# A change to a kernel

A Trainium2 kernel in Tile. Each change is traced through the code before it is run; then its result is given, and at the end why.

## The inputs

The reference program's inputs, by name, type and shape:

~~~text
x: float32 [8192, 32]
src: int32 [262144]
dst: int32 [262144]
edge_attr_32: float32 [262144, 32]
edge_attr_4: float32 [262144, 4]
edge_type_64: int32 [262144]
edge_weight: float32 [262144]
L0_gnn_weight: float32 [64, 32, 32]
L3_gnn_W1: float32 [32, 64]
L3_gnn_b1: float32 [64]
L3_gnn_W2: float32 [64, 256]
L3_gnn_b2: float32 [256]
L3_gnn_si_w0: float32 [8, 8]
L3_gnn_si_w1: float32 [8, 8]
~~~

## The kernel

This version passes the check below. Parts that the changes do not touch are left out, as marked.

~~~python
from contextlib import ExitStack
import numpy as np
import concourse.bacc as bacc
import concourse.bass as bass
import concourse.tile as tile
from concourse import mybir
from concourse._compat import with_exitstack
from concourse.bass_utils import run_bass_kernel_spmd
from concourse.masks import make_identity
FP = mybir.dt.float32
BF = mybir.dt.bfloat16
I32 = mybir.dt.int32
AF = mybir.ActivationFunctionType
OP = mybir.AluOpType
AX = mybir.AxisListType
PSUM = bass.MemoryType.PSUM
DRAM = bass.MemoryType.DRAM
P = 128
N = 8192
E = 262144
D = 32
R = 64
NB = N // P
# ... lines 24 to 27 left out
TT = E // P
GT = 8
GG = TT // GT
WS = N // GG
WT = 32
LC = 8
NC = E // P
TG = 4
# ... lines 36 to 44 left out
BC = 16
CH = 64
CC = 512
NCC = P * D // CC
def ready(c):
    return min(GG, 4 * (LC * (c + 1) - 1) + 5)
# ... lines 51 to 53 left out
def plan():
# ... lines 55 to 62 left out
    for g in range(GG):
# ... lines 64 to 66 left out
        while due >= 1:
            if job is None:
# ... lines 69 to 82 left out
    if job is not None:
        out[-1][4] = True
    return out
class Flow:
# ... lines 87 to 89 left out
    def after(self, *marks):
        for sem, n in filter(None, marks):
            if self.seen.get(id(sem), 0) < n:
                self.e.wait_ge(sem, n)
                self.seen[id(sem)] = n
        return self.e
    def mark(self, ins):
        ins.then_inc(self.sem, 1)
        self.n += 1
        self.seen_self = self.n
        return (self.sem, self.n)
# ... lines 101 to 107 left out
    def mark(self):
        return (self.sem, self.n)
MS = 64
# ... lines 111 to 116 left out
WIN = 48
# ... lines 118 to 121 left out
def in_order(ctx: ExitStack, tc, x, a, w0, w1, b1, w2, si, keep):
# ... lines 123 to 136 left out
    for name, dt in (("src", I32), ("row", I32), ("rel", FP)):
# ... lines 138 to 140 left out
    sb("iota_s", [P, P])
# ... lines 142 to 145 left out
    sb("small", [P, 8])
    sb("lnf", [P, 3, LC * D])
    sb("lns", [P, 4, LC])
    sb("arena", [P, AW])
    m["bank"] = pool.tile([P, 8, 512], FP, name="bank")
    res = keep.tile([P, NB, D], FP, name="x_a")
    m["x_a"] = res
# ... lines 153 to 156 left out
def raw_layers(tc, x, a, w0, w1, b1, w2, si, m, bad):
    nc = tc.nc
    PE, V, A, G, S = (Flow(tc, e, n) for e, n in ((nc.tensor, "pe"), (nc.vector, "dve"), (nc.scalar, "act"),
                                                  (nc.gpsimd, "pool"), (nc.sync, "sp")))
    bank, arena = m["bank"], m["arena"]
    x_a, x_b, src, row, rel = (m[k] for k in ("x_a", "x_b", "src", "row", "rel"))
    ident, shift, stack, small = (m[k] for k in ("ident", "shift", "stack", "small"))
    iota_s = m["iota_s"]
    ytab, xtab, hist, cmat = (m[k] for k in ("ytab", "xtab", "hist", "cmat"))
    amat = [m["amat0"], m["amat1"]]
    class Carve:
        def __init__(self, at=0):
            self.at = at
        def __call__(self, *shape, dt=FP, parts=P):
            n = int(np.prod(shape))
            words = n // {BF: 2, U8: 4}.get(dt, 1)
# ... lines 173 to 188 left out
    def own(f, ins):
        mk = f.mark(ins)
        f.after(mk)
        return mk
# ... lines 193 to 207 left out
    oh = cut(4, GT // 2, P, 2, dt=BF)
    xp = cut(4, GT, 3, D, dt=BF)
    win = cut(WIN, D)
# ... lines 211 to 216 left out
    nxt = cut(TT, dt=I32)
# ... lines 218 to 236 left out
    iota = bank[:, 7, 0:P]
# ... lines 238 to 240 left out
    dsti = rel.bitcast(I32)
# ... lines 242 to 246 left out
    nxt_in = load(A, "ld_nxt", nxt, a["nxt"])
# ... lines 248 to 252 left out
    g2 = G.mark(G.e.iota(base, pattern=[[WS, GG], [0, GT]], base=-WS, channel_multiplier=0))
    g0 = G.mark(G.e.iota(iota_s, pattern=[[1, P]], base=0, channel_multiplier=0,
# ... lines 255 to 263 left out
    own(G, G.e.affine_select(out=mask, in_=mask, compare_op=OP.is_ge, fill=0.0, base=0,
                             pattern=[[0, 16], [-8, 16]], channel_multiplier=1))
    g4 = G.mark(G.e.affine_select(out=mask, in_=mask, compare_op=OP.is_ge, fill=0.0, base=7,
                                  pattern=[[0, 16], [8, 16]], channel_multiplier=-1))
    nm = G.mark(G.e.iota(node, pattern=[[1, 64]], base=0, channel_multiplier=64,
                         allow_small_or_imprecise_dtypes=True))
    eps, ok = small[:, 0:1], small[:, 2:6]
    V.e.memset(eps, EPS)
    V.e.memset(small[:, 1:2], 1.0)
    V.after(g0)
    V.e.tensor_copy(m["iota_b"], iota_s[:, 0:16])
    pair = m["pair"]
    own(V, V.e.tensor_copy(pair, iota_s[:, :, None].to_broadcast([P, P, 2])))
    V.e.tensor_copy(iota, pair.rearrange("p c r -> p (c r)").bitcast(FP))
# ... lines 278 to 281 left out
    own(V, V.e.memset(small[:, 6:8], 0.0))
    begun = {}
    def beginnings():
        bf, xi = base.rearrange("p g t -> p (g t)"), x_a.rearrange("p d f -> p (d f)").bitcast(I32)
        V.after(dst_in, g2)
        own(V, V.e.tensor_tensor(bf, dsti, bf, op=OP.subtract))
        own(V, V.e.tensor_scalar(xi, bf, 15, None, op0=OP.bitwise_and))
        own(V, V.e.tensor_copy(lo_b.rearrange("p (n t g) -> p n t g", t=GT, g=16),
                               xi.rearrange("p (n g t) -> p n t g", t=GT, g=16)))
        own(V, V.e.tensor_scalar(xi, bf, 4, None, op0=OP.arith_shift_right))
# ... lines 292 to 294 left out
        own(V, V.e.tensor_tensor(nxt, dsti, nxt, op=OP.is_gt))
        V.e.tensor_reduce(ok[:, 2:3], nxt, AX.X, OP.max)
        own(V, V.e.tensor_copy(rel, bf))
# ... lines 298 to 313 left out
        for k in range(8):
# ... lines 315 to 323 left out
            cm = own(V, V.e.tensor_reduce(c16[:, 2 * k:2 * k + 2, :], ev, AX.X, OP.add))
            yield
        S.after(cm)
        hm = h_ld.add(S.e.dma_start(hist[2:GG + 2].rearrange("(s g) h c -> (g h) s c", s=16), c16))
        yield
        S.after(hm)
# ... lines 330 to 350 left out
        own(V, V.e.tensor_copy(small[:, 7:8], bank[:, 6, 0:1]))
        own(V, V.e.tensor_scalar(idx, pre[:, 1 - f, :], small[:, 7:8], None, op0=OP.add))
# ... lines 353 to 366 left out
        own(V, V.e.tensor_reduce(ok[:, 3:4], pre[:, f, :], AX.X, OP.max))
        V.e.tensor_reduce(ok[:, 0:1], rel, AX.X, OP.max)
        own(V, V.e.tensor_reduce(ok[:, 1:2], rel, AX.X, OP.min))
# ... lines 370 to 372 left out
        om = V.mark(V.e.tensor_scalar(ok[:, 3:4], ok[:, 3:4], float(MS), ok[:, 2:3], op0=OP.is_gt, op1=OP.max))
# ... lines 374 to 376 left out
        PE.after(om)
        pm = PE.mark(PE.e.matmul(bank[0:1, 6, 8:9], ok[:, 3:4], small[:, 1:2], start=True, stop=True))
# ... lines 379 to 389 left out
    for j in range(NB // 4):
        for c in range(4):
            if busy:
                busy = next(rest, 0) is None
            u = (4 * j + c) % NY
            ld = y_ld[u]
            for h in range(2):
# ... lines 397 to 406 left out
                freed[b] = Q.mark(Q.e.tensor_copy(o, yp) if Q is V else Q.e.activation(o, yp, AF.Copy))
# ... lines 408 to 410 left out
    x_in = load(S, "ld_x", x_a, x.rearrange("(d p) f -> p d f", p=P))
# ... lines 412 to 437 left out
    def normalize(l, c, acc, pm, x_in, x_out, x3=None, more=None):
        ds = slice(c * LC, (c + 1) * LC)
        y, yc, sq = (lnf[:, k].rearrange("p (d f) -> p d f", f=D) for k in range(3))
        V.after(pm, ln_last[0])
        read = own(V, V.e.tensor_add(y, acc.rearrange("p (d f) -> p d f", f=D), x_in[:, ds, :]))
        if more is not None:
            own(V, V.e.tensor_add(y, y, more[:, ds, :]))
        own(V, V.e.tensor_reduce(lns[:, 0], y, AX.X, OP.add))
        own(V, V.e.tensor_scalar(lns[:, 1], lns[:, 0], 1.0 / D, None, op0=OP.mult))
        vm = V.mark(V.e.tensor_sub(yc, y, lns[:, 1, :, None].to_broadcast([P, LC, D])))
        A.after(vm)
        V.after(A.mark(A.e.activation(sq, yc, AF.Square)))
        A.after(V.mark(V.e.tensor_reduce(lns[:, 2], sq, AX.X, OP.add)))
        V.after(A.mark(A.e.activation(lns[:, 0], lns[:, 2], AF.Sqrt, bias=eps, scale=1.0 / D)))
        own(V, V.e.reciprocal(lns[:, 3], lns[:, 0]))
        xo = x_out[:, ds, :]
        ln_last[0] = V.mark(V.e.tensor_tensor(xo, yc, lns[:, 3, :, None].to_broadcast([P, LC, D]), op=OP.mult))
        if x3 is not None:
            r1, r2 = y, sq
            V.after(ln_last[0])
            own(V, V.e.tensor_copy(x3[:, ds, 0:D], xo))
            own(V, V.e.tensor_sub(r1, xo, x3[:, ds, 0:D]))
            own(V, V.e.tensor_copy(x3[:, ds, D:2 * D], r1))
            own(V, V.e.tensor_sub(r2, r1, x3[:, ds, D:2 * D]))
            ln_last[0] = V.mark(V.e.tensor_copy(x3[:, ds, 2 * D:], r2))
        if l == 2:
            S.after(ln_last[0])
            x_st.add(S.e.dma_start(xtab.rearrange("(d p) f -> p d f", p=P)[:, ds, :], xo))
        return read
    def windows(c, acc, free):
        d0 = c * LC
        todo = []
        for j in [0, 1, 2, 3, -2, -1, 4]:
            lo, hi = 0, LC
# ... lines 472 to 477 left out
        nw = win.shape[1] // 4
        wv = win.rearrange("p (d j) f -> p d j f", j=4)
# ... lines 480 to 487 left out
        for n, (j, lo, hi, g0) in enumerate(pieces):
            ins = PE.e.matmul(acc[:, lo * D:hi * D].rearrange("p (d f) -> p d f", f=D),
# ... lines 490 to 497 left out
    def one_hot(o, t, n):
        return V.e.tensor_tensor(o, iota[:, None, :].to_broadcast([P, n, P]),
                                 rel[:, t:t + n, None].to_broadcast([P, n, P]), op=OP.is_equal)
# ... lines 501 to 507 left out
        V.e.tensor_scalar(holdi, srci, 7, None, op0=OP.arith_shift_right)
        own(V, V.e.tensor_tensor(key, key, node[:, :, None].to_broadcast([P, 64, MS]), op=OP.subtract))
        own(V, V.e.tensor_scalar(key, key, 0.0, 1000.0, op0=OP.not_equal, op1=OP.mult))
        own(V, V.e.tensor_scalar(srci, srci, 127, None, op0=OP.bitwise_and))
# ... lines 512 to 536 left out
    def matrices(i):
# ... lines 538 to 550 left out
        for q in range(4):
# ... lines 552 to 555 left out
            for j in range(4):
                for h in range(2):
                    hs_ = slice(64 * h, 64 * h + 64)
# ... lines 559 to 589 left out
    def load1(n, *more):
        c, z = items[n]
        k, before = slot_of(n)
        S.after(stored[8 * c + 6], stored[8 * c + 7], used1.get(before), *more)
        land1[n] = m_ld[k].add(S.e.dma_start(slot1[k], amat[c // 16][c % 16, z, 0:P * 2048].rearrange("(p w) -> p w", w=2048)))
    def pump():
        while loaded[0] < n_in + 5:
# ... lines 597 to 599 left out
            if made < 8 * (c + 1) or (before is not None and before >= 0 and before not in used1):
# ... lines 601 to 604 left out
    def products(n, acc, first, last):
# ... lines 606 to 609 left out
        for s in range(8):
            q = s % 4
            ins = PE.e.matmul(acc[q * D:(q + 1) * D, :].rearrange("p (u h j) -> p u h j", h=2, j=4),
                              x_b[:, 8 * z + s, :], mv[:, s], start=(first and s < 4), stop=(last and s >= 4),
# ... lines 614 to 616 left out
    def take(dest, acc, pm, *free):
        A.after(pm, *free)
        return A.mark(A.e.activation(dest.rearrange("p (u j h) -> p u h j", h=2, j=4),
                                     acc.rearrange("p (u h j) -> p u h j", h=2, j=4), AF.Copy))
# ... lines 621 to 643 left out
    def layer1(g):
        ended = []
        while order1 and order1[0][0] == g:
            _, c, z, first, last, h = order1.pop(0)
            n = n_in - len(order1) - 1
            PE.after(acc_free[0])
            pm = products(n, bank[:, 6, 256 * h:256 * (h + 1)], first, last)
            pump()
            if last:
# ... lines 653 to 668 left out
    def widen(c, ks=range(4)):
# ... lines 670 to 673 left out
        for k in ks:
            o = ring[k].rearrange("p (u r) -> p u r", r=64)
            ms = []
            for e, F in enumerate((V, A)):
                us = slice(SHARE[e], SHARE[e + 1])
                F.after(land[32 + c], ring_free[k])
                src_, dst_ = v[:, us, 64 * k:64 * (k + 1)], o[:, us, :]
                ms.append(F.mark(F.e.activation(dst_, src_, AF.Copy) if F is A else F.e.tensor_copy(dst_, src_)))
            cast[c].append(ms)
    def early_counts(g):
# ... lines 684 to 689 left out
        elif 4 <= k < 12:
            q, u = (k - 4) // 4, slice((k - 4) % 4 * 32, (k - 4) % 4 * 32 + 32)
# ... lines 692 to 698 left out
    NO = 4
    oh_free = [None] * NO
    agg_free = [freed[0], freed[0]]
    G.after(r0, *y_done)
    V.after(*y_done)
    own(V, V.e.tensor_copy(rel_b, rel))
# ... lines 705 to 707 left out
    done = 0
    per = 4
    AHEAD = 12
# ... lines 711 to 714 left out
    def fetch_rows(g, h, let):
        if g < GG:
            G.after(let)
            gathers(ytab, row, g * GT // WT, g * GT % WT + h * GT // 2, GT // 2)
            if h == 1:
                landed[g] = under_way[-1]
# ... lines 721 to 728 left out
        own(V, V.e.tensor_scalar(pi, xv.bitcast(I32), upper16, None, op0=OP.bitwise_and))
        V.e.tensor_copy(part[0], tf(x_ps))
        taken[k][g % 4] = own(V, V.e.tensor_tensor(r, xv, x_ps, op=OP.subtract))
        own(V, V.e.tensor_scalar(pi, r.bitcast(I32), upper16, None, op0=OP.bitwise_and))
# ... lines 733 to 735 left out
    def bank_out(n):
        V.after(sums_of[per * n + per - 1])
        agg_free[n % 2] = vm = V.mark(V.e.tensor_reduce(
            win[:, per * n % WIN:per * n % WIN + per, :], bank[:, n % 2, 0:per * 3 * D].rearrange("p (g c f) -> p g f c", c=3, f=D),
            AX.X, OP.add))
        return vm
    prev_parts = [None]
    for g in range(AHEAD):
        for h in range(2):
            fetch_rows(g, h, None)
    for g in range(GG + 2):
        if g >= 2 and (g - 2) % per == per - 1:
            vm = bank_out((g - 2) // per)
            while done < NB // LC and ready(done) <= g - 1:
                acc = bank[:, (g - 2) // per % 2, 0:LC * D]
                agg_free[(g - 2) // per % 2] = vm = normalize(0, done, acc, windows(done, acc, (vm,)), x_a, x_b)
                normed[done] = ln_last[0]
                done += 1
        if g >= GG:
            continue
        h, bk, c = g % NO, (g // per) % 2, g % per
# ... lines 757 to 759 left out
        pairs(oh[:, h], P, rel_b[:, g * GT:(g + 1) * GT])
        PE.after(parts(g))
        if c == 0:
            PE.after(agg_free[bk])
        for t in range(GT):
            ins = PE.e.matmul(bank[:, bk, 3 * c * D:3 * (c + 1) * D], oh[:, h, t // 2, :, t % 2],
# ... lines 766 to 768 left out
        fetch_rows(g + AHEAD, 0, sums_of[g])
# ... lines 770 to 775 left out
        fetch_rows(g + AHEAD, 1, now(PE))
        layer1(g)
        if made == CB and soon[0] is None:
            soon[0] = g
        if soon[0] is not None:
# ... lines 781 to 813 left out
    zf = [None, None]
    own_part = [None]
    zx_in = {}
    def self_part(j):
# ... lines 818 to 822 left out
        PE.after(normed2[j // 2], zf[u], own_part[0])
# ... lines 824 to 826 left out
    def self_rest(j):
        xv = x_b[:, 4 * j:4 * j + 4, :].rearrange("p d f -> p (d f)")
        u = j % 2
        PE.after(zx_in[j], zf[1 - u])
        V.after(PE.mark(PE.e.matmul(bank[:, 6, 0:P], zx[:, u], sis, start=True, stop=True)))
        zf[u] = V.mark(V.e.tensor_add(z[:, 4 * j:4 * j + 4, :].rearrange("p d f -> p (d f)"), bank[:, 6, 0:P], xv))
    def turn(l, c, n, am):
        nb = 2 if l == 1 else 4
        o = outs[0] % 2
        d0 = c * nb % LC
# ... lines 837 to 841 left out
        if d0 + nb == LC:
            out_free[o] = normalize(l, c * nb // LC, bank[:, 2 + o, 0:LC * D], pm, x_b if l == 1 else x_a,
                                    x_a if l == 1 else x_b, x3 if l == 1 else None,
                                    y1 if l == 1 else None)
            outs[0] += 1
            if l == 2:
                normed2[c * nb // LC] = ln_last[0]
# ... lines 849 to 859 left out
        if pend:
            turn(*pend)
        pend = (1, c, c, am)
        if c == 0:
            widen(0, [2])
    bring(1, pm)
    turn(*pend)
    ring_free[3] = pm
    widen(0, [3])
    PE.after(ln_last[0])
    lag = []
    self_todo, self_open = [], []
    for c in range(16):
        n = 32 + c
        b = n % 2
        if len(lag) > 1:
            c0 = lag[0][1]
            turn(*lag.pop(0))
            if c0 % 2 == 1:
                self_todo += [c0 - 1, c0]
        for j in self_open:
            self_rest(j)
        self_open = [j for j in self_todo if j < c - 3][:2]
        for j in self_open:
            self_todo.remove(j)
            self_part(j)
        PE.after(sum_bank[b])
        for k in range(4):
            PE.after(*cast[c][k])
            mv = ring[k].rearrange("p (u s j) -> p s u j", s=16, j=4)
            for s4 in range(4):
                for e in range(3):
                    for q in range(4):
                        s = 4 * s4 + q
                        ins = PE.e.matmul(bank[q * D:(q + 1) * D, b, 0:512].rearrange("p (u j) -> p u j", j=4),
                                          x3[:, 16 * k + s, e * D:(e + 1) * D], mv[:, s],
                                          start=(k == 0 and s4 == 0 and e == 0), stop=(k == 3 and s4 == 3 and e == 2),
                                          tile_position=(0, q * D))
            ring_free[k] = pm = PE.mark(ins)
        bring(c + 2)
        widen(c + 1)
        A.after(pm, sum_free[b])
        sum_bank[b] = am = A.mark(A.e.activation(
            sums[:, b, 0:512].rearrange("p (u j h) -> p u h j", h=2, j=4),
            bank[:, b, 0:512].rearrange("p (u h j) -> p u h j", h=2, j=4), AF.Copy))
        lag.append((2, c, n, am))
    for x in lag:
        turn(*x)
        if x[1] % 2 == 1:
            self_todo += [x[1] - 1, x[1]]
    free = [now(PE), now(V), now(A), now(G)]
    for j in self_open:
        self_rest(j)
    for j in self_todo:
        self_part(j)
        self_rest(j)
    cut = Carve()
    xg = cut(4, WT, D)
    win = cut(GG, D)
    taken[:] = [[None] * (WT // TP) for _ in range(4)]
    G.after(*free)
    w1_s = cut(64)
    b1_s = cut(1)
    w2_s = cut(256)
    b2_s = cut(256)
    hs = cut(2, 512)
    ef = cut(3, 2, 512)
    sh = cut(3, WT, 4)
    a0 = cut(2, WT, 16)
    vs = cut(8, 8, 3)
    a1 = cut(8, 8)
    vm = cut(2, WT, 3, 8)
    MW = 344
    NP, NO = 6, 6
    LAG3 = 4
    p = cut(NP, 4, MW)
    pr = cut(2, 4, 64)
    red = cut(2, 4, 8)
    oh = cut(NO, 4, P)
    r1 = cut(24)
# ... lines 940 to 946 stand in the diff
    for h in range(2):
        c_ld.add(S.e.dma_start(b1_s[64 * h:64 * h + 64], b1))
        c_ld.add(S.e.dma_start(w2_s[64 * h:64 * h + 64], w2[0:64, :]))
    c_in = c_ld.add(S.e.dma_start(b2_s, w2[64:65, :].to_broadcast([P, 256])))
    e_ld = [Landing(tc, f"ld_ef{k}") for k in range(3)]
    s_ld = [Landing(tc, f"ld_sh{k}") for k in range(3)]
    ef_free, sh_free = [None] * 3, [None] * 3
    NQ = TT // 4
    G.after(x_st.mark())
    batch = {}
    def fetch(s):
        k = s % 3
        S.after(ef_free[k], sh_free[k])
        e_in = e_ld[k].add(S.e.dma_start(ef[:, k], a["ea32"][:, 2 * s:2 * s + 2, :]))
        s_in = s_ld[k].add(S.e.dma_start(sh[:, k].rearrange("p t c -> p (t c)"),
                                         a["ea4"][:, 4 * s * WT:4 * (s + 1) * WT]))
        batch[s] = dict(e=e_in, s=s_in)
    AHEAD = 8
    rows = {}
    factor = {}
    def fetch_rows(q):
        if q < NQ:
            G.after(quad.get(q - AHEAD, {}).get("w"))
            rows[q // 2] = gathers(xtab, src, q // 8, q % 8 * 4, 4)
    def factors(r):
        k, landed = rows[r]
        s, ts = r // 4, slice(r % 4 * 8, r % 4 * 8 + 8)
        b = batch[s]
        b["xg"] = k
        u = s % 2
        if r % 4 == 0:
            shb = sh[:, s % 3]
            V.after(b["s"])
            V.after(V.mark(V.e.tensor_scalar(shb, shb, ALPHA, None, op0=OP.mult)))
        shv = sh[:, s % 3, ts]
        V.after(landed[-1], factor.get(r - 1))
        xv = xg[:, k, ts]
        v = xv[:, :, 8:].rearrange("p t (i m) -> p t i m", m=3)
        vmk = V.mark(V.e.tensor_tensor(vs, v, shv[:, :, None, 1:4].to_broadcast([P, 8, 8, 3]), op=OP.mult))
        V.e.tensor_tensor(a0[:, u, ts, 0:8], xv[:, :, 0:8], shv[:, :, 0:1].to_broadcast([P, 8, 8]), op=OP.mult)
        V.e.tensor_tensor(vm[:, u, ts].rearrange("p t m i -> p t i m"), v,
                          shv[:, :, None, 0:1].to_broadcast([P, 8, 8, 3]), op=OP.mult)
        V.after(vmk)
        rm = V.mark(V.e.tensor_reduce(a1, vs, AX.X, OP.add))
        V.after(rm)
        factor[r] = V.mark(V.e.tensor_scalar(a0[:, u, ts, 8:16], a1, float(C110), None, op0=OP.mult))
    fetch(0)
    fetch(1)
    fetch(2)
    PE.after(*free)
# ... lines 997 to 1026 stand in the diff
        return PE.e.matmul(bank[:, b, c0:512].rearrange("p (r c) -> p r c", c=256), ident,
                           b2_s[:, None, :].to_broadcast([P, 2 - c0 // 256, 256]), start=(c0 == 0), stop=True,
                           skip_group_check=True)
    def biases(k, wp):
        A.after(w_free[k])
        return A.mark(A.e.activation(wp, b2_s[:, None, :].to_broadcast([P, 4, 256]), AF.Copy))
    for q in range(AHEAD):
        fetch_rows(q)
# ... lines 1035 to 1066 stand in the diff
        V.after(prev)
        if q < NQ:
            V.after(factor[q // 2])
        V.after(quad.get(q - NP, {}).get("a"))
        ins = None
        if 0 <= q - 2 < NQ:
            c = q - 2
            ins = V.e.tensor_tensor(p[:, c % NP, :, 320:344].rearrange("p t (o m) -> p t o m", m=3),
                                    red[:, c % 2, :, :, None].to_broadcast([P, 4, 8, 3]),
                                    sh[:, (c // 8) % 3, (c % 8) * 4:(c % 8) * 4 + 4, None, 1:4].to_broadcast([P, 4, 8, 3]),
                                    op=OP.mult)
# ... lines 1078 to 1089 stand in the diff
                              xg[:, batch[s]["xg"], qs, None, 0:8].to_broadcast([P, 4, 8, 8]), op=OP.mult)
            V.e.tensor_tensor(pq[:, :, 0:128].rearrange("p t (o k) -> p t o k", k=16),
                              wp[:, :, 0:128].rearrange("p t (o k) -> p t o k", k=16),
                              a0[:, u, qs, None, :].to_broadcast([P, 4, 8, 16]), op=OP.mult)
            for mm in range(3):
                ins = V.e.tensor_tensor(pq[:, :, 128 + 64 * mm:192 + 64 * mm].rearrange("p t (o i) -> p t o i", i=8),
                                        wp[:, :, 192:256].rearrange("p t (o i) -> p t o i", i=8),
                                  vm[:, u, qs, mm, None, :].to_broadcast([P, 4, 8, 8]), op=OP.mult)
        if ins is not None:
            d = V.mark(ins)
            if q < NQ + 2:
                quad.setdefault(q, {})["v"] = d
            if q < NQ:
                w_free[k] = d
                if 4 * (q + 1) % TP == 0:
                    taken[batch[s]["xg"]][4 * (q % 8) // TP] = d
            if 0 <= q - 2 < NQ and (q - 2) % 8 == 7:
                s = (q - 2) // 8
                sh_free[s % 3] = d
                if s + 3 < NS:
                    fetch(s + 3)
# ... lines 1111 to 1129 stand in the diff
    nc = tc.nc
    V, A, G, T = nc.vector, nc.scalar, nc.gpsimd, nc.tensor
    dram = ctx.enter_context(tc.tile_pool(name="dram", bufs=1, space=DRAM))
    const = ctx.enter_context(tc.tile_pool(name="const", bufs=1))
    recs = dram.tile([NSLOT, W], FP, name="recs")
    ytab = dram.tile([N * R, D], FP, name="ytab")
    xtabs = [dram.tile([N, D], FP, name=f"xtab{i}") for i in range(3)]
    parts = [dram.tile([NG, P, D], FP, name=f"parts{i}") for i in range(4)]
    ident = const.tile([P, P], FP, name="ident")
    make_identity(nc, ident)
    iota_n = const.tile([P, P], FP, name="iota_n")
    G.iota(iota_n, pattern=[[1, P]], base=0, channel_multiplier=0, allow_small_or_imprecise_dtypes=True)
    iota_p = const.tile([P, 1], FP, name="iota_p")
    G.iota(iota_p, pattern=[[0, 1]], base=0, channel_multiplier=1, allow_small_or_imprecise_dtypes=True)
    eps = const.tile([P, 1], FP, name="eps")
    V.memset(eps, EPS)
    ones_f = const.tile([P, P], FP, name="ones_f")
    V.memset(ones_f, 1.0)
    gsel = const.tile([P, 5, NB], FP, name="gsel")
    with ExitStack() as ph:
        big = ph.enter_context(tc.tile_pool(name="big", bufs=1))
        wk = ph.enter_context(tc.tile_pool(name="wk", bufs=2))
        rp = ph.enter_context(tc.tile_pool(name="rp", bufs=3))
        ps = ph.enter_context(tc.tile_pool(name="ps", bufs=1, space=PSUM))
        dst_i = big.tile([P, NC], I32, name="dst_i")
        nc.sync.dma_start(dst_i, dst.rearrange("(p c) -> p c", p=P))
        src_i = big.tile([P, NC], I32, name="src_i")
        A.dma_start(src_i, src.rearrange("(p c) -> p c", p=P))
        et_i = big.tile([P, NC], I32, name="et_i")
        A.dma_start(et_i, et.rearrange("(p c) -> p c", p=P))
        ew_s = big.tile([P, NC], FP, name="ew_s")
        nc.sync.dma_start(ew_s, ew.rearrange("(p c) -> p c", p=P))
        bk_i = big.tile([P, NC], I32, name="bk_i")
        V.tensor_scalar(bk_i, dst_i, 7, None, op0=OP.arith_shift_right)
        bk = big.tile([P, NC], BF, name="bk")
        V.tensor_copy(bk, bk_i)
        lo_i = big.tile([P, NC], I32, name="lo_i")
        V.tensor_scalar(lo_i, dst_i, 127, None, op0=OP.bitwise_and)
        cnt = big.tile([P, NB], FP, name="cnt")
        for b in range(NB):
            eq = wk.tile([P, NC], BF, name="eq")
            V.tensor_scalar(eq, bk, float(b), None, op0=OP.is_equal, op1=OP.add, accum_out=cnt[:, b:b + 1])
        upper = big.tile([P, P], FP, name="upper")
        V.tensor_scalar(upper, iota_n, iota_p, None, op0=OP.is_gt)
        upper_b = big.tile([P, P], BF, name="upper_b")
        V.tensor_copy(upper_b, upper)
        ones_b = big.tile([P, P], BF, name="ones_b")
        V.memset(ones_b, 1.0)
        def groups_of(shape, n, name):
            i = big.tile(shape, I32, name=name + "_i")
            V.tensor_scalar(i, n, float(GE - 1), None, op0=OP.add)
            j = big.tile(shape, I32, name=name + "_j")
            V.tensor_scalar(j, i, GE.bit_length() - 1, None, op0=OP.arith_shift_right)
            f = big.tile(shape, FP, name=name)
            V.tensor_copy(f, j)
            return f
        nb_ps = ps.tile([NB, P], FP, name="pa")
        T.matmul(nb_ps, cnt, ones_f, start=True, stop=True)
        pg = groups_of([NB, P], nb_ps, "pg")
        gs_ps = ps.tile([P, NB], FP, name="pa")
        T.matmul(gs_ps, pg, upper[:NB, :NB], start=True, stop=True)
        gstart = big.tile([P, NB], FP, name="gstart")
        V.tensor_copy(gstart, gs_ps)
        ge_ps = ps.tile([P, NB], FP, name="pa")
        T.matmul(ge_ps, pg, ident[:NB, :NB], start=True, stop=True)
        gend = big.tile([P, NB], FP, name="gend")
        V.tensor_add(gend, gstart, ge_ps)
        gid = big.tile([P, 5], FP, name="gid")
        G.iota(gid, pattern=[[P, 5]], base=0, channel_multiplier=1, allow_small_or_imprecise_dtypes=True)
        for c in range(5):
            lt = big.tile([P, NB], FP, name="lt")
            V.tensor_scalar(lt, gend, gid[:, c:c + 1], None, op0=OP.is_gt)
            V.scalar_tensor_tensor(gsel[:, c, :], gstart, gid[:, c:c + 1], lt, op0=OP.is_le, op1=OP.mult)
        nn_ps = ps.tile([P, 1], FP, name="pa")
        cnt2 = big.tile([P, NB, 2], FP, name="cnt2")
        V.tensor_copy(cnt2, cnt[:, :, None].to_broadcast([P, NB, 2]))
        T.matmul(nn_ps, cnt2.rearrange("p b h -> p (b h)"), ones_f[:, :1], start=True, stop=True)
        pn = big.tile([P, 2], FP, name="pn")
        V.tensor_copy(pn[:, 1:2], nn_ps)
        pgc = groups_of([P, 1], pn[:, 1:2], "pgc")
        V.tensor_copy(pn[:, 0:1], pgc)
        half = big.tile([P, NB, 2], FP, name="half")
        G.iota(half, pattern=[[2, NB], [0, 2]], base=0, channel_multiplier=0, allow_small_or_imprecise_dtypes=True)
        par_i = big.tile([P, 1], I32, name="par_i")
        G.iota(par_i, pattern=[[0, 1]], base=0, channel_multiplier=1)
        par_j = big.tile([P, 1], I32, name="par_j")
        V.tensor_scalar(par_j, par_i, 1, None, op0=OP.bitwise_and)
# ... lines 1217 to 1236 left out
        V.tensor_scalar(s_(4), s_(3), float(GE), s_(2), op0=OP.mult, op1=OP.add)
# ... lines 1238 to 1241 left out
        G.iota(jv, pattern=[[1, half_ge]], base=0, channel_multiplier=0, allow_small_or_imprecise_dtypes=True)
        V.tensor_scalar(s_(7), par, float(half_ge), None, op0=OP.mult)
        jw = big.tile([P, half_ge], FP, name="jw")
        V.tensor_scalar(jw, jv, s_(7), None, op0=OP.add)
        used = big.tile([P, half_ge], FP, name="used")
        V.tensor_scalar(used, jw, s_(1), s_(6), op0=OP.is_lt, op1=OP.mult)
        ppos = big.tile([P, half_ge], I32, name="ppos")
        V.scalar_tensor_tensor(ppos, jw, s_(5), used, op0=OP.add, op1=OP.add)
# ... lines 1250 to 1258 left out
        G.iota(iota_b, pattern=[[1, NB], [0, BC]], base=0, channel_multiplier=0, allow_small_or_imprecise_dtypes=True)
        before = big.tile([P, BC, BC], BF, name="before")
# ... lines 1261 to 1271 left out
            yp = ps.tile([P, R * D], FP, name="py")
# ... lines 1273 to 1278 left out
        V.tensor_scalar(run, gstart, float(GE), None, op0=OP.mult)
        ea32_v = ea32.rearrange("(p c) d -> p c d", p=P)
        ea4_v = ea4.rearrange("(p c) d -> p c d", p=P)
        for ch in range(NC // CH):
            cs = slice(ch * CH, (ch + 1) * CH)
# ... lines 1284 to 1303 left out
            V.tensor_reduce(pos, pw, AX.X, OP.add)
            sel = wk.tile([P, nk, BC], FP, name="sel")
            for k in range(nk):
                oh = wk.tile([P, NB, BC], BF, name="oh")
                V.tensor_tensor(oh, iota_b, bkc[:, k, None, :].to_broadcast([P, NB, BC]), op=OP.is_equal)
                s = wk.tile([P, NB], BF, name="s")
                with nc.allow_low_precision(reason="whole numbers up to 16"):
                    V.tensor_reduce(s, oh, AX.X, OP.add)
# ... lines 1312 to 1320 left out
                V.tensor_tensor(pr, oh, base[:, :, None].to_broadcast([P, NB, BC]), op=OP.mult)
                V.tensor_reduce(sel[:, k], pr.rearrange("p b c -> p c b"), AX.X, OP.add)
# ... lines 1323 to 1339 left out
    def layer(l, table, x_in, x_out):
        with ExitStack() as ph:
            sb = ph.enter_context(tc.tile_pool(name=f"sb{l}", bufs=2))
            pst = ph.enter_context(tc.tile_pool(name=f"ps{l}", bufs=1, space=PSUM))
            if l == 3:
                w1_s = sb.tile([P, TG, 64], FP, name="w1_s", bufs=1)
                V.memset(w1_s, 0.0)
                for t in range(TG):
                    nc.sync.dma_start(w1_s[t * D:(t + 1) * D, t, :], w1)
                b1_s = sb.tile([64, 1], FP, name="b1_s", bufs=1)
                nc.sync.dma_start(b1_s, b1)
                w2_s = sb.tile([65, 256], FP, name="w2_s", bufs=1)
                nc.sync.dma_start(w2_s, w2)
# ... lines 1353 to 1357 left out
            for g in range(NSG):
                ts = slice(g * ST, (g + 1) * ST)
                gs = slice(g * SG, (g + 1) * SG)
# ... lines 1361 to 1373 left out
                elif l == 3:
                    msg = edge_products(sb, pst, g, rc, xg, w1_s, b1_s, w2_s, hts)
# ... lines 1376 to 1378 left out
                for q in range(SG):
                    oh = sb.tile([P, TG, P], FP, name="oh", bufs=4)
                    t0 = g * ST + q * TG
                    V.tensor_tensor(oh, iota_n[:, None, :].to_broadcast([P, TG, P]),
                                    meta[:, t0:t0 + TG, 2:3].to_broadcast([P, TG, P]), op=OP.is_equal)
                    for t in range(TG):
                        T.matmul(agg[:, q, :], oh[:, t, :], msg[:, q * TG + t, :], start=(t == 0), stop=(t == TG - 1))
# ... lines 1386 to 1388 left out
        with ExitStack() as ph:
            sb = ph.enter_context(tc.tile_pool(name=f"ln{l}", bufs=2))
            pst = ph.enter_context(tc.tile_pool(name=f"lnps{l}", bufs=2, space=PSUM))
# ... lines 1392 to 1399 left out
            for c in range(NCC):
                cs = slice(c * CC, (c + 1) * CC)
# ... lines 1402 to 1405 left out
                acc = pst.tile([NB, CC], FP, name="acc")
                for a in range(5):
                    k = P if a < 4 else NG - 4 * P
                    T.matmul(acc, gsel[:k, a, :], pt[:k, a, :], start=(a == 0), stop=(a == 4))
                y = sb.tile([NB, nn, D], FP, name="y")
                yf = y.rearrange("b n d -> b (n d)")
                V.tensor_add(yf, acc, x_in[:, cs])
# ... lines 1413 to 1423 left out
                V.tensor_reduce(st[:, 0], y, AX.X, OP.add)
# ... lines 1425 to 1428 left out
                A.activation(sq, yc, AF.Square)
                V.tensor_reduce(st[:, 2], sq, AX.X, OP.add)
                sd = sb.tile([NB, nn], FP, name="sd")
                A.activation(sd, st[:, 2], AF.Sqrt, bias=eps[:NB], scale=1.0 / D)
# ... lines 1433 to 1437 left out
    def edge_products(sb, pst, g, rc, xg, w1_s, b1_s, w2_s, hts):
# ... lines 1439 to 1447 left out
        V.tensor_reduce(a0[:, :, 8:16], vs, AX.X, OP.add)
# ... lines 1449 to 1455 left out
        for q in range(SG):
            qs = slice(q * TG, (q + 1) * TG)
# ... lines 1458 to 1462 left out
            for t in range(TG):
                T.matmul(h_p[:, t, :], w1_s[:, t, :], ef, start=True, stop=True)
            h = hts[(g * SG + q) % len(hts)]
            A.activation(h[0:64], h_p, AF.Relu, bias=b1_s)
            w_p = pst.tile([P, TG, 256], FP, name="w_p", bufs=2)
            for t in range(TG):
                T.matmul(w_p[:, t, :], h[:, t, :], w2_s, start=True, stop=True)
# ... lines 1470 to 1472 left out
            V.tensor_reduce(msg[:, qs, 0:8], p0, AX.X, OP.add)
# ... lines 1474 to 1481 left out
            V.tensor_reduce(red[:, qs], p1.rearrange("p t k (o i) -> p t (k o) i", i=8), AX.X, OP.add)
# ... lines 1483 to 1502 left out
def kernel(**inputs):
# ... lines 1504 to 1520 left out
    laid["nxt"] = np.append(arrays["dst"][1:], arrays["dst"][-1:]).reshape(TT, P).T
# ... lines 1522 to 1532 left out
    more = {k[5:]: nc.dram_tensor(k, v.shape, mybir.dt.from_np(v.dtype), kind="ExternalInput").ap()
# ... lines 1534 to 1539 left out
~~~

## The check

Each version is built for the chip and then run in the instruction-level simulator with its race detector on. The run must end, and the outputs must be finite and agree with the reference within bounds. A version can fail by a data race, a semaphore race, a deadlock, NaN or inf, wrong values, a read of memory that it has not written, or a refusal by the build. The simulator fills memory that was never written with NaN and refuses most reads of bytes that still belong to an earlier tile. Tile gives a tile its slot at its first write; tiles of one tag take their slots in the order in which the code first writes them, while other ready work may be reordered; a deadlock over slots is found when the kernel is built.

## Change 1, to the kernel above

~~~diff
--- before.py
+++ after.py
@@ -940,7 +940,7 @@
     assert cut.at <= TOP
     S.after(*free)
     V.after(*free)
-    own(V, V.e.tensor_copy(iota, iota_s))
+    neg = own(V, V.e.tensor_scalar(rel, rel, -1.0, None, op0=OP.mult))
     c_ld = Landing(tc, "ld_c")
     for q in range(4):
         c_ld.add(S.e.dma_start(w1_s[q * D:(q + 1) * D, :], w1))
@@ -997,30 +997,30 @@
     A.after(*free)
     A.after(c_in)
     h_free = None
-    w_free = [zf[0], zf[1]]
-    agg_free = [None, None]
+    w_free = [None] * 3
+    agg_free = [None]
     quad = {}
     w_mark = {}
     nxt = [0]
     done = 0
     def w_bank():
-        k = nxt[0] % 2
+        k = nxt[0] % 3
         nxt[0] += 1
-        return k, bank[:, 3 + 2 * k:5 + 2 * k, :].rearrange("p b (h c) -> p (b h) c", c=256)
+        return k, bank[:, 2 * k:2 * k + 2, :].rearrange("p b (h c) -> p (b h) c", c=256)
     def hidden(q):
         s = q // 8
         k = s % 3
         PE.after(batch[s]["e"], quad.get(q - 1, {}).get("h", h_free))
         for h in range(2):
             r = q % 4 + h
-            ins = PE.e.matmul(bank[64 * h:64 * h + 64, 2, :], w1_s[r * D:(r + 1) * D, :],
+            ins = PE.e.matmul(bank[64 * h:64 * h + 64, 7, :], w1_s[r * D:(r + 1) * D, :],
                               ef[r * D:(r + 1) * D, k, (q % 8) // 4, :], start=True, stop=True,
                               tile_position=(r * D, 64 * h))
         pm = PE.mark(ins)
         if q % 8 == 6:
             ef_free[k] = pm
         A.after(pm, quad.get(q - 3, {}).get("w"))
-        hm = A.mark(A.e.activation(hs[:, q // 2 % 2], bank[:, 2, :], AF.Relu, bias=b1_s))
+        hm = A.mark(A.e.activation(hs[:, q // 2 % 2], bank[:, 7, :], AF.Relu, bias=b1_s))
         quad[q] = dict(h=hm)
         quad[q + 1] = dict(h=hm)
     def written(b, c0):
@@ -1035,32 +1035,45 @@
     factors(0)
     PE.after(c_in, *zf)
     hidden(0)
-    for b in range(3, 7):
+    for b in range(6):
         ins = written(b, 0)
-    w_free[:] = [PE.mark(ins)] * 2
-    for q in range(NQ + LAG3 + 2):
-        if q < NQ:
-            k, wp = w_bank()
-            bm = biases(k, wp)
+    w_free[:] = [PE.mark(ins)] * 3
+    def weights(q):
+        if q >= NQ:
+            return
+        k, wp = w_bank()
+        bm = biases(k, wp)
         if q % 2 == 0 and q + 2 < NQ:
             hidden(q + 2)
-        if q < NQ:
-            PE.after(quad[q]["h"], bm)
-            for t in (0, 2, 1, 3):
-                hp, c0 = slice(32 * (t & 2), 32 * (t & 2) + 64), 256 * (q % 2) + t % 2 * P
-                ins = PE.e.matmul(wp[:, t, :], hs[hp, q // 2 % 2, c0:c0 + P], w2_s[hp], start=False, stop=True,
-                                  skip_group_check=True)
-            quad[q]["w"] = PE.mark(ins)
-            quad[q]["k"] = k, wp
-            fetch_rows(q + AHEAD)
-        c = q - LAG3
-        if 0 <= c < NQ:
-            g = c // 2
-            PE.after(quad[c + 2]["v"], agg_free[g % 2] if c % 2 == 0 else None)
-            for t in range(4):
-                ins = PE.e.matmul(bank[:, g % 2, 0:MW], oh[:, c % NO, t, :], p[:, c % NP, t, :],
-                                  start=(c % 2 == 0 and t == 0), stop=(c % 2 == 1 and t == 3))
-            quad[c]["a"] = PE.mark(ins)
+        PE.after(quad[q]["h"], bm)
+        for t in (0, 2, 1, 3):
+            hp, c0 = slice(32 * (t & 2), 32 * (t & 2) + 64), 256 * (q % 2) + t % 2 * P
+            ins = PE.e.matmul(wp[:, t, :], hs[hp, q // 2 % 2, c0:c0 + P], w2_s[hp], start=False, stop=True,
+                              skip_group_check=True)
+        quad[q]["w"] = PE.mark(ins)
+        quad[q]["k"] = k, wp
+        fetch_rows(q + AHEAD)
+        A.after(neg, quad.get(q - NO, {}).get("a"))
+        o = oh[:, q % NO]
+        for t in range(4):
+            om = A.mark(A.e.activation(o[:, t], iota_s, AF.Square, bias=rel[:, 4 * q + t:4 * q + t + 1]))
+        A.after(om)
+        quad[q]["o"] = A.mark(A.e.activation(o, o, AF.Relu, bias=small[:, 1:2], scale=-1.0))
+    def take_up(q):
+        c = q - LAG3 - 1
+        if not (0 <= c < NQ and c % 2 == 1):
+            return
+        g = c // 2
+        V.after(quad[c]["a"])
+        V.e.tensor_reduce(win[:, g, 0:8], bank[:, 6, 0:128].rearrange("p (o k) -> p o k", k=16), AX.X, OP.add)
+        rm = V.mark(V.e.tensor_reduce(r1, bank[:, 6, 128:320].rearrange("p (mo i) -> p mo i", i=8), AX.X, OP.add))
+        V.after(rm)
+        agg_free[0] = V.mark(V.e.tensor_tensor(win[:, g, 8:].rearrange("p (o m) -> p o m", m=3),
+                                               bank[:, 6, 320:344].rearrange("p (o m) -> p o m", m=3),
+                                               r1.rearrange("p (m o) -> p o m", o=8), op=OP.add))
+    weights(0)
+    for q in range(NQ + LAG3 + 2):
+        weights(q + 1)
         prev = (V.sem, V.n)
         if q % 2 == 0 and q + 2 < NQ:
             factors(q // 2 + 1)
@@ -1078,12 +1091,20 @@
         if 0 <= q - 1 < NQ:
             ins = V.e.tensor_reduce(red[:, (q - 1) % 2], pr[:, (q - 1) % 2].rearrange("p t (o i) -> p t o i", i=8),
                                     AX.X, OP.add)
+        take_up(q)
+        c = q - LAG3
+        if 0 <= c < NQ:
+            g = c // 2
+            PE.after(quad[c]["o"], quad[c + 2]["v"], agg_free[0] if c % 2 == 0 else None)
+            for t in range(4):
+                pin = PE.e.matmul(bank[:, 6, 0:MW], oh[:, c % NO, t, :], p[:, c % NP, t, :],
+                                  start=(c % 2 == 0 and t == 0), stop=(c % 2 == 1 and t == 3))
+            quad[c]["a"] = PE.mark(pin)
         if q < NQ:
             k, wp = quad[q]["k"]
             s, u = q // 8, (q // 8) % 2
             qs = slice((q % 8) * 4, (q % 8) * 4 + 4)
             pq = p[:, q % NP]
-            one_hot(oh[:, q % NO], 4 * q, 4)
             V.after(quad[q]["w"])
             V.e.tensor_tensor(pr[:, q % 2].rearrange("p t (o i) -> p t o i", i=8),
                               wp[:, :, 128:192].rearrange("p t (o i) -> p t o i", i=8),
@@ -1111,19 +1132,12 @@
         c = q - LAG3 - 1
         if 0 <= c < NQ and c % 2 == 1:
             g = c // 2
-            V.after(quad[c]["a"])
-            V.e.tensor_reduce(win[:, g, 0:8], bank[:, g % 2, 0:128].rearrange("p (o k) -> p o k", k=16), AX.X, OP.add)
-            rm = V.mark(V.e.tensor_reduce(r1, bank[:, g % 2, 128:320].rearrange("p (mo i) -> p mo i", i=8), AX.X, OP.add))
-            V.after(rm)
-            gm = V.mark(V.e.tensor_tensor(win[:, g, 8:].rearrange("p (o m) -> p o m", m=3),
-                                          bank[:, g % 2, 320:344].rearrange("p (o m) -> p o m", m=3),
-                                          r1.rearrange("p (m o) -> p o m", o=8), op=OP.add))
-            agg_free[g % 2] = gm
+            gm = agg_free[0]
             while done < NB // LC and ready(done) <= g + 1:
                 k, wp = w_bank()
-                acc = bank[:, 3 + 2 * k, 0:LC * D]
+                acc = bank[:, 2 * k, 0:LC * D]
                 windows(done, acc, (w_free[k], gm))
-                w_free[k] = normalize(3, done, acc, PE.mark(written(3 + 2 * k, 256)), z, x_a)
+                w_free[k] = normalize(3, done, acc, PE.mark(written(2 * k, 256)), z, x_a)
                 done += 1
 @with_exitstack
 def any_order(ctx: ExitStack, tc, x, src, dst, ea32, ea4, et, ew, w0, w1, b1, w2, si, out):
~~~

### Trace

1. The diff, hunk by hunk.
- Hunk 1: the refill of `iota` (bank 7) goes. `rel` is negated in place on the Vector engine, with mark `neg`.
- Hunk 2: `w_free` has three entries and `agg_free` one. Weights use banks 0-5 in pairs (`2 * k`, k mod 3), and the hidden layer uses bank 7.
- Hunk 3: `written` covers banks 0-5. Per-quad PE/ACT work becomes `weights(q)`, run one quad ahead, and it builds `oh` on ACT with Square then Relu. The aggregate drain becomes `take_up(q)` on bank 6.
- Hunk 4: `take_up(q)` and the aggregate matmuls are called between the `red` reduce and the product block. `one_hot` is removed.
- Hunk 5: the old drain goes, `gm = agg_free[0]`, and the window accumulator is `bank[:, 2 * k, ...]`.

2. One-hot operands. Square of `iota_s + (-rel)` is 0 on a match and at least 1 otherwise for whole numbers. `Relu(1 - sq)` then gives 1 or 0. The per-partition bias `rel[:, 4 * q + t:4 * q + t + 1]` is [P, 1] fp32, and `small[:, 1:2]` was set by `V.e.memset(small[:, 1:2], 1.0)`; printed later writes touch columns 2-5 and 6-7. `A.after(neg, ...)` orders the negation. Older Vector reads of `rel` precede `V.after(*free)`, and ACT's in-place Relu follows `A.after(om)`. Closed.

3. Is a reused `oh` slot free? `weights(q + 1)` in trip q needs `quad[q - 5]["a"]`, since NO is 6. That entry is stored in trip q-1, where c = q-5. At q = 5, `weights(6)` waits for `quad[0]["a"]`, set in trip 4. Closed by `A.after(neg, quad.get(q - NO, {}).get("a"))`.

4. Do the repurposed banks collide with earlier users? PE passes `PE.after(*free)`, then `PE.after(c_in, *zf)`, before touching bank 7 or banks 0-5. The last self-part reads of bank 6 are the `V.e.tensor_add(...)` marked in `zf`. The body of `self_part` is left out. `written` primes all six weight banks with `start=True`, so the weight matmuls with `start=False` add to ACT's bias data. This matches the PSUM page of the Trainium skill: engine writes leave the written bits alone and set bits mean accumulate.

5. Weight bank rotation. Trips 0, 1, 2 use k = 0, 1, 2. In trip q, `weights(q + 1)` reuses the bank of quad q-2, whose `w_free[k] = d` came in trip q-2. At a window step the next bank is already drained and waited for by `w_free[k]`; while q is below NQ it is that of quad q-1. Could three window steps in one trip reach the bank of the outstanding quad q+1? `ready` gives 33, 65, ..., 225, 256 while g rises by one per odd c, so only one step falls in each trip. Closed.

6. Deadlock over the lookahead. In trip q the PE queue has the weights of q+1, then the aggregate of c = q-4. ACT's bias for q+1 needs Vector's mark of trip q-2, and its one-hot needs the aggregate of q-5, issued in trip q-1. Vector in trip q needs `quad[q]["w"]`, issued in trip q-1. Every wait points backward. `hidden(8s)` now runs in trip 8s-3, while `fetch(s)` for s >= 3 is issued in trip 8s-15, so the `batch` entry exists. No cycle.

7. Bank 6 in a middle trip. At q = 100, `take_up` has c = 95 and waits for `quad[95]["a"]` from trip 99. It reduces columns 0:128, reduces 128:320 into `r1` with mark `rm`, waits for `rm`, adds, and marks `agg_free[0]`. PE then waits for that mark before c = 96 starts a fresh group. The counts agree provided marks are numbered in the order the instructions stand on the Vector queue.

8. Is that numbering kept? `mark` does `ins.then_inc(self.sem, 1)` and `self.n += 1`, so a number is assigned at the call. The increment belongs to the instruction, wherever that already stands in the queue. The trip's variable `ins` is set by the `c = q - 2` multiply or the `red` reduce, and `d = V.mark(ins)` comes after `take_up`. For q < NQ (512) the product loop over `mm` reassigns `ins` to an instruction after `take_up`, so trips 0-511 are in order.

9. The tail. At q = 512:
- `0 <= q - 1 < NQ` holds with 511, so `ins` is the `red` reduce.
- `take_up(512)` has c = 512 - 4 - 1 = 507, odd and below 512, so it runs.
- The product block is skipped, so `ins` stays the `red` reduce.

Let the Vector count before this be n. Marks are assigned as `rm` = n+1, `agg_free[0]` = n+2, `d` = n+3. On the queue the marked instructions stand in another order: `red` reduce, `r1` reduce, final add. Their increments therefore bring the semaphore to n+1, n+2 and n+3 in that order.

10. What do the waits now prove? `V.after(rm)` waits for n+1, which the `red` reduce supplies. The add that reads `r1` is no longer ordered behind the reduce that writes `r1`. The VectorE page of the Trainium skill says the pipeline DRAIN does not make a same-engine read-after-write safe and that AWS's compiler treats one as needing a semaphore; this semaphore wait proves only the older instruction.

11. The cross-engine effect. In the same trip c = 508 is even, so PE executes `PE.after(quad[c]["o"], quad[c + 2]["v"], agg_free[0] ...)`. `quad[510]["v"]` is from trip 510, and `agg_free[0]` is n+2, reached when the `r1` reduce ends. Does any other wait cover the final add? `quad[508]["o"]` is an ACT mark whose waits point to older aggregates, so none does. PE may then write `bank[:, 6, 0:MW]` with `start=True` while Vector reads `bank[:, 6, 320:344]` for quad 507. The PSUM page of the Trainium skill names a TensorE write against a VectorE read in one bank and quadrant as a collision.

12. Other tail trips. At q = 513 `ins` is the multiply for c = 511, but `take_up` has c = 508, even, and does nothing. At 514 and 516 `take_up` runs with `ins` None, so its marks are in order. `quad[512]["v"]` = n+3 only over-waits. The total count stays right, so nothing hangs. Only trip 512 is broken, and every run reaches it.

13. Weighing. Rotation, lookahead, one-hot values and window banks hold. The fault is the late `V.mark(ins)` at q = 512, which leaves `r1` and bank 6 unordered on every schedule. All increments on this semaphore come from the Vector queue in order, so the natural report is unordered memory accesses rather than an ambiguous wait. The forecast is a data race, with a semaphore race as the lesser alternative.

Verdict before the run: it fails with a data race (chance of passing: 6 in 100).

### Result

The version failed with a data race.

~~~text
RaceCondition: Single-core race (core 0)
READ(f_arena_86) without proper synchronization with prior op WRITE(f_arena_86) which is DVE instruction #8979, but this READ is only synchronized with DVE instructions through #8977.
Prior Instruction I-63556 : DVE TensorReduce out=[dt.float32@f_arena_86_set+32065:[[41200, 128], [1, 24]]] in=[dt.float32@bank_87_set+3200:[[4096, 128], [8, 24], [1, 8]]] op=AluOpType.add axis=AxisListType.X  update:S[dve_done]++1
Current Instruction I-63558 : DVE TensorTensor wait:S[dve_done]>=4082 out=[dt.float32@f_arena_86_set+12200:[[41200, 128], [1, 24]]] in=[dt.float32@bank_87_set+3392:[[4096, 128], [1, 24]], dt.float32@f_arena_86_set+32065:[[41200, 128], [1, 8], [8, 3]]] op=AluOpType.add  update:S[dve_done]++1
~~~

## Trying a fix

Steps 9 and 10 found it: I-63558 is the final add, its wait 4082 is `rm` = n+1, and that proves only #8977, the `red` reduce, whereas #8979 (I-63556) writes `r1`. In the tail `ins` must be marked before `take_up(q)`.

~~~diff
--- before.py
+++ after.py
@@ -1092,4 +1092,6 @@
             ins = V.e.tensor_reduce(red[:, (q - 1) % 2], pr[:, (q - 1) % 2].rearrange("p t (o i) -> p t o i", i=8),
                                     AX.X, OP.add)
+        if q >= NQ and ins is not None:
+            d = V.mark(ins)
         take_up(q)
         c = q - LAG3
@@ -1118,5 +1120,6 @@
                                   vm[:, u, qs, mm, None, :].to_broadcast([P, 4, 8, 8]), op=OP.mult)
         if ins is not None:
-            d = V.mark(ins)
+            if q < NQ:
+                d = V.mark(ins)
             if q < NQ + 2:
                 quad.setdefault(q, {})["v"] = d
~~~

At q = 512 the `red` reduce now takes n+1, the `r1` reduce n+2 and the final add n+3, so both `V.after(rm)` and the PE wait on `agg_free[0]` name the right instruction. Each `ins` is still marked exactly once, so totals hold, and `d` is set in trips 512 and 513 where it is stored. Earlier trips are unchanged. The remaining risk is a value or ordering fault that the race stopped short of showing. Chance of passing: 88 in 100.

The patched version passed the check.

The run confirms that the order of numbers at q = 512 was the fault the check met, and no second one showed; the patched version was not run on a chip. The patch cures it and keeps all of the change. "`ins` must be marked before `take_up(q)`" is too strong: calling `take_up(q)` above the lines that set `ins` would also keep the numbers in queue order. The printed lines show no other place to mend.

## Why change 1 failed

A mark takes its number at the call, but its increment fires from the instruction's place in the queue, so a wait for a mark whose number is below its instruction's place among the queue's marked instructions does not prove that instruction. Numbering marks in queue order avoids this. The rule follows from the lines of `mark`. The original kernel drained the aggregate after `d = V.mark(ins)`, which kept that order even where the product block is skipped.

A chip would likely be harmed (not run): the VectorE page says DRAIN does not make a same-engine read-after-write safe, and the PSUM page makes the matmul write against the add's read of bank 6 a collision if the two overlap in time.

The trace in hindsight. Steps 8 to 10 decided it, and the message bears out their arithmetic.

Step 6 is false in one place: "ACT's bias for q+1 needs Vector's mark of trip q-2". After a window step in trip q-1 has taken one of the three banks, `weights(q + 1)` gets quad q-1's bank and needs trip q-1's mark. The next trip does the same, and the one after it gets the window step's own bank. These waits still point backward, so no cycle follows. Step 5's "`weights(q + 1)` reuses the bank of quad q-2" is false in the same trips; the bank is still safe there, because `biases` waits for that bank's own `w_free[k]`.

Step 4 rested partly on the left-out body of `self_part`; the patched version changes nothing there, and it passed.

Step 11's second fault, PE overwriting bank 6 before the final add has read it, is not in the message, and no run tested it alone. The patched version lacks it, since `agg_free[0]` again names that add.

To carry over. When a change moves marked instructions between an instruction and its own later `mark`, run the trips where the usual reassignment of that variable is skipped, the tail above all, and compare mark numbers with queue order.
